# A change to a kernel

A Trainium2 kernel in raw Bass. Each change is traced through the code before it is run; then its result is given, and at the end why.

## The inputs

From the reference program:

~~~python
kernel_name = 'mk_conv_preact_d2_conv_nchw1024_r2_dc38d5'
_drawn_inputs = setup_inputs
def setup_inputs(seed: int=0):
    np.random.seed(seed)
    _w = jnp.asarray
    def _rec_inputs():
        import jax
        import jax.numpy as jnp
        _gk = jax.random.key(seed)
        x = -0.000125 + 0.9999 * jax.random.normal(jax.random.fold_in(_gk, 1), (8, 512, 32, 32), jnp.float32)
        return x
    x = _rec_inputs()
    def _L0_conv_setup():
        import jax, jax.numpy as jnp
        import numpy as np
        CS = 5
        PAD = CS // 2
        EPS = 1e-12
        key = jax.random.key(seed)
        k1, k2, k3 = jax.random.split(key, 3)
        B, C, H, W = (8, 512, 32, 32)
        OC, INC = (512, C + CS * CS)
        feature = jax.random.normal(k1, (B, C, H, W), dtype=jnp.float32)
        conv_w = jax.random.normal(k2, (OC, INC), dtype=jnp.float32) * 0.02
        conv_b = jax.random.normal(k3, (OC,), dtype=jnp.float32) * 0.02
        return {'feature': feature, 'conv_w': conv_w, 'conv_b': conv_b}
    _L0_conv_all = _L0_conv_setup()
    _L0_conv_in = {k: v for k, v in _L0_conv_all.items() if k in ('conv_w', 'conv_b')}
    del _L0_conv_all
    def _L1_conv_setup():
        import jax, jax.numpy as jnp
        import numpy as np
        K = 5
        PAD = K // 2
        EPS = 1e-12
        key = jax.random.key(seed)
        k1, k2, k3 = jax.random.split(key, 3)
        b, c, h, w = (8, 512, 32, 32)
        out_ch = 512
        feature = jax.random.normal(k1, (b, c, h, w), dtype=jnp.float32)
        conv_w = jax.random.normal(k2, (out_ch, c + K * K), dtype=jnp.float32) * 0.02
        conv_b = jax.random.normal(k3, (out_ch,), dtype=jnp.float32) * 0.02
        return {'feature': feature, 'conv_w': conv_w, 'conv_b': conv_b}
    _L1_conv_all = _L1_conv_setup()
    _L1_conv_in = {k: v for k, v in _L1_conv_all.items() if k in ('conv_w', 'conv_b')}
    del _L1_conv_all
    return {'x': x, 'L0_conv_conv_w': _L0_conv_in['conv_w'], 'L0_conv_conv_b': _L0_conv_in['conv_b'], 'L1_conv_conv_w': _L1_conv_in['conv_w'], 'L1_conv_conv_b': _L1_conv_in['conv_b']}
def setup_inputs(seed=0):
    import zlib
    import numpy as np
    out = dict(_drawn_inputs(seed))
    spreads = {}
    factors = {'L0_conv_conv_b': 4.569, 'L1_conv_conv_b': 4.788}
    for name, (base, spread) in spreads.items():
        noise = np.random.default_rng([zlib.crc32(name.encode()), seed]).standard_normal(out[name].shape)
        drawn = base * np.exp(spread * noise) if base else spread * noise
        out[name] = jnp.asarray(drawn.astype(out[name].dtype))
    for name, factor in factors.items():
        out[name] = (out[name] * factor).astype(out[name].dtype)
    return out
~~~

## The kernel

This version passes the check below. Parts that the changes do not touch are left out, as marked.

~~~python
from contextlib import ExitStack
import concourse.bass as bass
from concourse import mybir
ALU = mybir.AluOpType
ACT = mybir.ActivationFunctionType
AX = mybir.AxisListType
F32 = mybir.dt.float32
F16 = mybir.dt.float16
I32 = mybir.dt.int32
P = 128
HALF = 512
BATCHES, LAYERS = 8, 2
UNITS = BATCHES * LAYERS
TEAM = 4
RING = 4
XRING = 5
V_SCALE = 256.0
W_SCALE = 1024.0
def unit_layer(u):
    return u // TEAM % LAYERS
def unit_batch(u):
    return u // (LAYERS * TEAM) * TEAM + u % TEAM
ORDER = [(unit_layer(u), unit_batch(u)) for u in range(UNITS)]
assert sorted(ORDER) == [(l, b) for l in range(LAYERS) for b in range(BATCHES)]
def build(nc, x, w0, b0, w1, b1, out):
    B, C, HI, WI = x.shape
    PIX = HI * WI
    KT = C // P
    CI = w0.shape[1]
    S = 5
    R = S // 2
    NS = S * S
    GROUP = C // 32
    TR, TC = 8, 16
    DOWN, ACROSS = HI // TR, WI // TC
    BLOCKS = DOWN * ACROSS
    BR, BC = TR + 2 * R, TC + 2 * R
    BAND = BR * BC
    PAIRS = DOWN
    REACH = 2 * R * BC + S
    CENTRE = R * BC + R
    SPAN = HALF // WI
    PW = WI + 2 * R
    PSZ = PW * (HI + 2 * R)
    RN_ROW = NS
    BACK = NS + 1
    NROWS = BACK + NS
    HALVES = 2
    FOLD = BLOCKS // HALVES
    H_PART = 64
    FRAME = (HI // HALVES + 2 * R) * PW
    HALF_PSZ = PSZ // HALVES
    QUARTERS = 4
    QROWS = HI // QUARTERS
    QPIX = QROWS * WI
    QRUN = QROWS * PW
    QPARTS = NS * QUARTERS
    B_PITCH = PSZ
    A_PITCH = S * (B_PITCH + PW) - 1
    ROWS_SZ = (NS + 1) * PSZ + S * A_PITCH
    WL_PITCH = BLOCKS * BAND + 4
    HL_PITCH = TC * (WL_PITCH + 1) - BC
    GSZ = TR * HL_PITCH + TC
    HELD = TC + R
    GROUPS = 2 * KT
    BANKS = 5
    BN = 6
# ... lines 68 to 73 left out
    with ctx:
        def sb(name, shape, dt):
            return ctx.enter_context(nc.sbuf_tensor(name, shape, dt))
        def ps(name, shape, dt):
            return ctx.enter_context(nc.psum_tensor(name, shape, dt))
        def sem(name):
            return ctx.enter_context(nc.semaphore(name))
        band_dram = nc.dram_tensor("band_dram", (2, GSZ), F32)
        rows_dram = nc.dram_tensor("rows_dram", (2, ROWS_SZ), F32)
# ... lines 83 to 105 left out
        mv = sb("mv", [P, KT, 2], F32)
# ... lines 107 to 110 left out
        gtmp = sb("gtmp", [P, KT], F32)
# ... lines 112 to 119 left out
        wup = sb("wup", [P, LAYERS, KT], F32)
# ... lines 121 to 123 left out
        w_raw = [a[:, 0:KT * CI].rearrange("p (t n) -> p t n", t=KT) for a in (
            w_raw0,
            xs[:, XRING - 1, :, :].rearrange("p t n -> p (t n)"))]
        conv_ps = ps("conv_ps", [P, BANKS, HALF], F32)
        gram_ps = ps("gram_ps", [P, 2, HALF], F32)
        turn_ps = ps("turn_ps", [P, HALF], F32)
        const_step = sem("const_step")
        w_in = [[sem(f"w_in{l}_{m}") for m in range(KT)] for l in range(LAYERS)]
        bias_in = [sem(f"bias_in{l}") for l in range(LAYERS)]
        x_in = [[sem(f"x_in{q}_{t}") for t in range(KT)] for q in range(XRING)]
        x_out = [sem(f"x_out{t}") for t in range(KT)]
        w_step = sem("w_step")
        w_scaled = sem("w_scaled")
        w_scaled_act = sem("w_scaled_act")
        w_turned = sem("w_turned")
        w_high = sem("w_high")
# ... lines 140 to 165 left out
        CONSTS = 10
        BN_STEPS = KT + KT + 2
        GN_STEPS = 11
        RN_STEPS = 8
        CORR_STEPS = 5
        VOL_PARTS = 3
        W_STEPS = KT + 5
        W_HIGHS = KT + 2
        W_LOWS = KT + 1
        def wait(eng, s, value):
            if value > 0:
                eng.wait_ge(s, value)
        def ring_slot(b):
            return b % XRING
        def valid(u):
            return 0 <= u < UNITS
        def image(a):
            return a.rearrange("p (h w) -> p h w", w=WI)
        def framed(a):
            return a.rearrange("p (h w) -> p h w", w=PW)
        def held_rows(p):
            return max(p * TR - R, 0), min((p + 1) * TR + R, HI)
        def gram_at(u, p):
            return conv_ps[:, p, :] if u == 0 else gram_ps[:, p % 2, :]
        def w_turned_at(l, n):
            if l == 0:
                return gram_ps[:, n % KT, :] if n % KT < 2 else conv_ps[:, 6 - n, :]
            return gram_ps[:, n % 2, :]
        def conv_turn(u, g):
            return (GROUPS - 2) * u + min(g, BANKS)
        def conv_at(u, g):
            if g in IN_GRAM:
                return gram_ps[:, g - BANKS, :]
            return conv_ps[:, (conv_turn(u, g) + PAIRS) % BANKS, :]
        def bank_user(u, g):
            u, g = divmod(conv_turn(u, g) - BANKS, GROUPS - 2)
            return GROUPS * u + (g if g < BANKS else GROUPS - 1)
        def turn_at(k):
            return 3 if k < 7 else 4
        def held(u):
            return 6 if u < 6 else 4
        def v2_at(u, t):
            return w_raw0[:, (t - 2) * PIX:(t - 1) * PIX] if u < 2 and t >= 2 else v2[:, t % 2, :]
        def v2_free(u, t):
            if u < 2:
                return KT * (u - 1) + t + 1
            return KT + t + 1 if u == 2 and t < 2 else KT * u + t - 1
        STEADY = 3
        SLOTS = UNITS + 1
        NORM_AT = 2
        W1_MAX_SLOT, W1_SLOT = 2, 3
        W1_AT = {4: (0, 1), 5: (2, 3), 6: (4,)}
        V2_ON_POOL = (0, 1, 2)
        EARLY = 2
        WARM = 22
        IN_GRAM = (BANKS, BANKS + 1)
        def first_group(k):
            return min(max(7 * k - 1, GROUPS * (k - 1)), GROUPS * UNITS)
        def group_of(k, j):
            i = first_group(k) + j
            return divmod(i, GROUPS) if i < first_group(k + 1) else None
        def views_of_rows(eng, k):
            eng.wait_ge(rows_out, 64 * (k + 1))
            wait(eng, corr_step, CORR_STEPS * k)
            arrived = mirror_in if k >= EARLY else first_mirror_in
            base = k % 2 * ROWS_SZ
            run = QRUN - 2 * R
            quarters = [QRUN, QUARTERS]
            eng.dma_start(mirror[:, 0:run],
                           bass.AP(rows_dram, base + (NS + 1) * PSZ, [[B_PITCH + PW, NS], quarters, [1, run]])
                           ).then_inc(arrived, 16)
            eng.dma_start(rn_own[:, 0:run],
                           bass.AP(rows_dram, base + RN_ROW * PSZ + R * PW + R, [[0, NS], quarters, [1, run]])
                           ).then_inc(arrived, 16)
            eng.dma_start(own[:, 0:run],
                           bass.AP(rows_dram, base + R * PW + R, [[PSZ, NS], quarters, [1, run]])
                           ).then_inc(arrived, 16)
        def views_of_lengths(eng, k):
            eng.wait_ge(rows_out, 64 * (k + 1))
            wait(eng, corr_step, CORR_STEPS * k)
            run = QRUN - 2 * R
            for c in range(QUARTERS):
                eng.dma_start(rn_far[c:QPARTS:QUARTERS, 0:run],
                               bass.AP(rows_dram, k % 2 * ROWS_SZ + RN_ROW * PSZ + c * QRUN, [[1, S], [PW, S], [1, run]])
                               ).then_inc(mirror_in, 16)
        def volume_in(eng, k):
            eng.wait_ge(corr_step, CORR_STEPS * (k + 1))
            wait(eng, conv, GROUPS * (k - 1))
            for at, part in ((0, 0), (32, 1), (64, 0)):
                eng.dma_start(vol[at:at + NS, k % 2, :].rearrange("s (q n) -> s q n", q=QUARTERS),
                               corr_h[:, part, :]).then_inc(vol_in, 16)
        def wait_views(eng, k):
            if k < EARLY:
                eng.wait_ge(first_mirror_in, 16 * 3 * (k + 1))
            eng.wait_ge(mirror_in, 16 * (QUARTERS * (k + 1) + 3 * max(k + 1 - EARLY, 0)))
        block = ctx.enter_context(nc.Block())
        @block.sync
        def _(sp):
            def load(b):
                for t in range(KT):
                    sp.dma_start(xs[:, ring_slot(b), t, :], x_v[b, :, t, :]).then_inc(x_in[ring_slot(b)][t], 16)
            def load_weights(l):
                for m in range(KT):
                    sp.dma_start(w_raw[l][:, m, :], weights[l][m * P:(m + 1) * P, :]).then_inc(w_in[l][m], 16)
            def load_bias(l):
                with nc.allow_non_contiguous_dma(reason="512 bias values, once"):
                    sp.dma_start(bias[:, l, :], biases[l].rearrange("(t p) -> p t", p=P)).then_inc(bias_in[l], 16)
            def tiles_out(u, tiles):
                if valid(u) and unit_layer(u) == 1:
                    b = unit_batch(u)
                    for t in tiles:
                        sp.wait_ge(x_sum, GROUPS * u + 2 * t + 2)
                        sp.dma_start(out_v[b, :, t, :], xs[:, ring_slot(b), t, :]).then_inc(x_out[t], 16)
            def tiles_in(u):
                b = unit_batch(u) + XRING if valid(u) and unit_layer(u) == 1 else BATCHES
                if b < BATCHES:
                    for t in range(KT):
                        sp.wait_ge(x_out[t], 16 * (b - XRING + 1))
                        sp.dma_start(xs[:, ring_slot(b), t, :], x_v[b, :, t, :]).then_inc(x_in[ring_slot(b)][t], 16)
# ... lines 285 to 297 left out
            def rows_to_dram(k):
                sp.wait_ge(rows_a, k + 1)
                wait(sp, corr_step, CORR_STEPS * (k - 1))
                base = k % 2 * ROWS_SZ
                for h in range(HALVES):
                    top = base + h * HALF_PSZ
                    at, n = h * H_PART, slice(h * (FRAME - HALF_PSZ), h * (FRAME - HALF_PSZ) + HALF_PSZ)
                    sp.dma_start(bass.AP(rows_dram, top, [[PSZ, NS + 1], [1, HALF_PSZ]]),
                                 rows[at:at + NS + 1, n]).then_inc(rows_out, 16)
                    sp.dma_start(bass.AP(rows_dram, top + (NS + 1) * PSZ, [[A_PITCH, S], [B_PITCH, S], [1, HALF_PSZ]]),
                                 rows[at + BACK:at + NROWS, n]).then_inc(rows_out, 16)
# ... lines 309 to 326 left out
            for k in range(STEADY, SLOTS):
# ... lines 328 to 333 left out
                tiles_out(k - 1, (0,))
                if k == W1_SLOT:
                    sp.wait_ge(w_turned, LAYERS * (KT + 1))
                    load(TEAM)
# ... lines 338 to 341 left out
        def _(pool):
            pool.memset(avg[:, :], 1.0 / GROUP).then_inc(const_step, 1)
            pool.memset(ident[:, :], 0.0).then_inc(const_step, 1)
            pool.wait_ge(const_step, 2)
            avg_v = avg[:, :].rearrange("p (g c) -> p g c", c=GROUP)
            pool.affine_select(out=avg_v, in_=avg_v, compare_op=ALU.is_ge, fill=0.0, base=0,
                               pattern=[[-GROUP, P // GROUP], [0, GROUP]], channel_multiplier=1
                               ).then_inc(const_step, 1)
            pool.affine_select(out=ident[:, :], in_=ident[:, :], compare_op=ALU.not_equal, fill=1.0, base=0,
                               pattern=[[-1, P]], channel_multiplier=1).then_inc(const_step, 1)
            pool.wait_ge(const_step, 4)
            pool.affine_select(out=avg_v, in_=avg_v, compare_op=ALU.is_ge, fill=0.0, base=GROUP - 1,
                               pattern=[[GROUP, P // GROUP], [0, GROUP]], channel_multiplier=-1
                               ).then_inc(const_step, 1)
            pool.memset(rows[:, :], 0.0).then_inc(const_step, 1)
            pool.memset(band[:, :, :], 0.0).then_inc(const_step, 1)
            pool.memset(vol[:, :, :], 0.0).then_inc(const_step, 1)
            pool.memset(wvol[:, :, :], 0.0).then_inc(const_step, 1)
            pool.memset(nbr[:, :, NROWS:H_PART], 0.0).then_inc(const_step, 1)
            def scaled_weights(l):
                pool.wait_ge(w_step, W_STEPS * (l + 1))
                for m in range(KT if l else 2):
                    pool.tensor_scalar(w_raw[l][:, m, :], w_raw[l][:, m, :], wup[:, l, m:m + 1], 1.0,
                                       ALU.mult, ALU.mult).then_inc(w_scaled, 1)
            def half_weights(l):
                for t in range(KT):
                    pool.wait_ge(w_high, W_HIGHS * l + t + 1)
                    pool.tensor_scalar(whh[:, l, t, :], wh[:, l, t, :], 0.5, 1.0, ALU.mult, ALU.mult
                                       ).then_inc(w_half, 1)
            def double_tiles(u, tiles):
                pool.wait_ge(gn_step, GN_STEPS * (u + 1))
                for t in tiles:
                    wait(pool, low, v2_free(u, t))
                    pool.tensor_scalar(v2_at(u, t), xs[:, ring_slot(unit_batch(u)), t, :],
                                       affine[:, 1, 0, t:t + 1], affine[:, 1, 1, t:t + 1], ALU.mult, ALU.add
                                       ).then_inc(twice, 1)
            scaled_weights(0)
            double_tiles(0, range(KT))
            double_tiles(1, range(KT))
            views_of_lengths(pool, 0)
            volume_in(pool, 0)
            double_tiles(2, range(KT))
            views_of_lengths(pool, 1)
            volume_in(pool, 1)
            for k in range(EARLY, UNITS):
                if k == W1_MAX_SLOT:
                    scaled_weights(1)
                if k == W1_SLOT:
                    half_weights(1)
                views_of_rows(pool, k)
                views_of_lengths(pool, k)
                volume_in(pool, k)
        @block.tensor
        def _(pe):
            pe.wait_ge(const_step, CONSTS)
            def average(u):
                pe.wait_ge(bn_step, BN_STEPS * (u + 1))
                if u > 1:
                    pe.wait_ge(rows_a, u - 1)
                pe.matmul(turn_ps[:, 0:2 * KT], avg[:, :], mv[:, :, :].rearrange("p t s -> p (t s)"),
                          start=True, stop=True).then_inc(group_avg, 1)
            def product(u, p, c, t, part):
                r0, r1 = held_rows(p)
                c0 = 0 if c == 0 else WI - HELD
                at = c * HALF // 2
                return pe.matmul(gram_at(u, p)[:, at:at + HELD * (r1 - r0)],
                                 strips[:, t, c, p * P:(p + 1) * P],
                                 image(opnd[:, u % RING, part, t, :])[:, r0:r1, c0:c0 + HELD],
                                 start=(t == 0 and part == 0 and (u > 0 or c == 0)),
                                 stop=(t == KT - 1 and part == 1 and (u > 0 or c == 1)))
            def first_products():
                for t in range(KT):
                    pe.wait_ge(high, t + 1)
                    pe.wait_ge(stripped, t + 1)
                    pe.wait_ge(low, t + 1)
                    for p in range(PAIRS):
                        for c in range(ACROSS):
                            for part in range(2):
                                last = product(0, p, c, t, part)
                        if t == KT - 1:
                            last.then_inc(gram, 1)
            def products(u, p):
                if p == 0:
                    pe.wait_ge(high, KT * (u + 1))
                    pe.wait_ge(low, KT * (u + 1))
                    pe.wait_ge(stripped, KT * (u + 1))
                pe.wait_ge(band_sb, PAIRS * u + p - 1)
                if u > 1 and p < 2:
                    pe.wait_ge(relu, GROUPS * (u - 2) + BANKS + p + 1)
                if u == W1_SLOT + 1:
                    pe.wait_ge(w_low, W_LOWS * LAYERS)
                for c in range(ACROSS):
                    for t in range(KT):
                        for part in range(2):
                            last = product(u, p, c, t, part)
                last.then_inc(gram, 1)
            def turn_weights(l, n):
                pe.wait_ge(w_scaled_act, 2)
                pe.wait_ge(w_scaled, KT * l + 2)
                bank = w_turned_at(l, n)
                if l == 0 and n == KT:
                    pe.wait_ge(w_low, 1)
                if l == 1:
                    pe.wait_ge(relu, GROUPS * (W1_SLOT - 1) + BANKS + 2)
                if l == 1:
                    pe.wait_ge(band_sb, PAIRS * (W1_SLOT + 1))
                    pe.wait_ge(w_low, W_LOWS + max(n - 1, 0))
                for m in range(KT):
                    cols = slice(n * P, (n + 1) * P) if n < KT else slice(C, CI)
                    last = pe.transpose(bank[0:cols.stop - cols.start, m * P:(m + 1) * P],
                                        w_raw[l][:, m, cols], ident[:, :])
                last.then_inc(w_turned, 1)
            def turn(u):
                pe.wait_ge(rn_step, RN_STEPS * (u + 1))
                pe.wait_ge(gn_step, GN_STEPS * min(u + 1, UNITS - 1) + 1)
                both = nbr[:, :, :].rearrange("p (i h) n -> p i (h n)", h=HALVES)
                for i in range(FOLD):
                    at = i % ACROSS * TC
                    last = pe.transpose(image(turn_ps[0:H_PART + NROWS, :])[:, i // ACROSS * TR:(i // ACROSS + 1) * TR,
                                                                              at:at + TC],
                                        both[:, i, 0:H_PART + NROWS], ident[:, :])
                last.then_inc(turned, 1)
            def channels(u, g):
                l, m, n = unit_layer(u), g // 2, g % 2
                if g in IN_GRAM:
                    wait(pe, band_sb, PAIRS * min(u + 2, UNITS) - 2 + g - BANKS + 1)
                    wait(pe, relu, GROUPS * (u - 1) + g + 1)
                else:
                    wait(pe, relu, bank_user(u, g) + 1)
                if u == 0 and g < BANKS:
                    wait(pe, band_sb, g)
                for t in range(KT):
                    for w, part in ((wh, 0), (wl, 0), (whh, 1)):
                        pe.matmul(conv_at(u, g), w[:, l, t, m * P:(m + 1) * P],
                                  opnd[:, u % RING, part, t, n * HALF:(n + 1) * HALF],
                                  start=(t == 0 and w is wh), stop=False)
            def volume(u, g):
                l, m, n = unit_layer(u), g // 2, g % 2
                if g == 0:
                    pe.wait_ge(vol_in, 16 * VOL_PARTS * (u + 1))
                    if u == 0:
                        pe.wait_ge(w_low, W_LOWS)
                        pe.wait_ge(w_high, W_HIGHS)
                pe.matmul(conv_at(u, g), wvol[0:96, l, m * P:(m + 1) * P],
                          vol[0:96, u % 2, n * HALF:(n + 1) * HALF], start=False, stop=True).then_inc(conv, 1)
            def volumes(u, g):
                if g == held(u):
                    for h in range(g):
                        volume(u, h)
                if g >= held(u):
                    volume(u, g)
            def whole_group(u, g):
                channels(u, g)
                volumes(u, g)
            for n in range(KT + 1):
                turn_weights(0, n)
            average(0)
            pe.wait_ge(gn_step, 1)
            for i in range(WARM):
                pe.matmul(turn_ps[:, :], vol[:, 0, 0:P], vol[:, 1, 0:HALF], start=True, stop=True)
            pe.wait_ge(w_low, KT)
            pe.wait_ge(w_half, KT)
            first_products()
            for g in range(2):
                channels(0, g)
            average(1)
            for g in range(2, 4):
                channels(0, g)
            turn(0)
            channels(0, 4)
            for p in range(PAIRS):
                products(1, p)
            whole_group(0, 5)
            whole_group(0, 6)
            average(2)
            whole_group(0, 7)
            for g in range(2):
                channels(1, g)
            turn(1)
            for g in range(2, 4):
                channels(1, g)
            for p in range(PAIRS):
                products(2, p)
                if p == 1:
                    average(3)
            whole_group(1, 4)
            whole_group(1, 5)
            whole_group(1, 6)
            whole_group(1, 7)
            whole_group(2, 0)
            turn(2)
            for g in range(1, 4):
                whole_group(2, g)
            for k in range(STEADY, SLOTS):
                if valid(k):
                    for p in range(PAIRS):
                        products(k, p)
                        if p == 1 and valid(k + 1):
                            average(k + 1)
                for j in range(GROUPS):
                    for n in W1_AT.get(j, ()) if k == W1_SLOT else ():
                        turn_weights(1, n)
                    job = group_of(k, j)
# ... lines 545 to 547 left out
                    if u == TEAM and g == 0:
                        pe.wait_ge(w_low, W_LOWS * LAYERS)
                        pe.wait_ge(w_half, KT * LAYERS)
                    channels(u, g)
                    if j == turn_at(k) and valid(k):
                        turn(k)
                    volumes(u, g)
        @block.scalar
        def _(act):
            act.wait_ge(const_step, CONSTS)
            act.activation(carrier[:, 0:1], ident[:, 0:1], ACT.Sqrt)
            def high_weights(l, n):
                act.wait_ge(w_turned, (KT + 1) * l + n + 1)
                if n < KT:
                    act.activation(wh[:, l, n, :], w_turned_at(l, n), ACT.Copy).then_inc(w_high, 1)
                    if l == 0:
                        act.wait_ge(w_high, n + 1)
                        act.activation(whh[:, l, n, :], wh[:, l, n, :], ACT.Copy, scale=0.5).then_inc(w_half, 1)
                    return
                for at in (0, 32):
                    act.activation(wvol[at:at + NS, l, :], w_turned_at(l, n)[0:NS, :], ACT.Copy
                                   ).then_inc(w_high, 1)
            def deviations(u):
                act.wait_ge(gn_step, GN_STEPS * u + 4)
                act.activation(gstd[:, :], gvar[:, :], ACT.Sqrt).then_inc(gn_root, 1)
            def norm_tile(u, t):
                if t == 0:
                    act.wait_ge(gn_step, GN_STEPS * (u + 1))
                act.activation(opnd[:, u % RING, 0, t, :], xs[:, ring_slot(unit_batch(u)), t, :], ACT.Identity,
                               bias=affine[:, 0, 1, t:t + 1], scale=affine[:, 0, 0, t:t + 1]).then_inc(high, 1)
            def double_tile(u, t):
                wait(act, low, v2_free(u, t))
                act.activation(v2_at(u, t), xs[:, ring_slot(unit_batch(u)), t, :], ACT.Identity,
                               bias=affine[:, 1, 1, t:t + 1], scale=affine[:, 1, 0, t:t + 1]).then_inc(twice, 1)
            def band_out_of_psum(u, p):
                act.wait_ge(gram, PAIRS * u + p + 1)
                if p == 0:
                    wait(act, band_out, 16 * PAIRS * u)
                r0, r1 = held_rows(p)
                bp, gp = band[:, p, :], gram_at(u, p)
                dst = bass.AP(bp.tensor, bp.offset + (r0 - (p * TR - R)) * BC + R,
                              [list(bp.ap[0]), [BAND - R, ACROSS], [BC, r1 - r0], [1, HELD]])
                src = bass.AP(gp.tensor, gp.offset,
                              [list(gp.ap[0]), [HALF // 2, ACROSS], [HELD, r1 - r0], [1, HELD]])
                act.activation(dst, src, ACT.Copy).then_inc(band_sb, 1)
            def lengths(u):
                act.wait_ge(rn_step, RN_STEPS * u + 1)
                act.activation(nrm[:, :], nsq[:, :], ACT.Sqrt).then_inc(rn_root, 1)
            def rows_out_of_psum(u):
                act.wait_ge(turned, u + 1)
                wait(act, rows_out, 64 * u)
                act.activation(framed(rows[:, :])[:, R:R + HI // HALVES, R:R + WI],
                               image(turn_ps[0:H_PART + NROWS, :]), ACT.Copy).then_inc(rows_a, 1)
            def rectified(u, g):
                l, m = unit_layer(u), g // 2
                if g == 0:
                    act.wait_ge(bias_in[l], 16)
                act.wait_ge(conv, GROUPS * u + g + 1)
                wait(act, x_sum, GROUPS * u + g - 1)
                act.activation(act_out[:, g % 2, :], conv_at(u, g), ACT.Relu,
                               bias=bias[:, l, m:m + 1], scale=wdown[:, l, m:m + 1]).then_inc(relu, 1)
            act.wait_ge(w_step, W_STEPS)
            for m in range(2, KT):
                act.activation(w_raw[0][:, m, :], w_raw[0][:, m, :], ACT.Copy, scale=wup[:, 0, m:m + 1]
                               ).then_inc(w_scaled_act, 1)
            for n in range(KT + 1):
                high_weights(0, n)
            deviations(0)
            for t in range(KT):
                norm_tile(0, t)
            for p in range(PAIRS):
                band_out_of_psum(0, p)
            deviations(1)
            norm_tile(1, 0)
            lengths(0)
            for t in range(1, KT):
                norm_tile(1, t)
            rows_out_of_psum(0)
            for p in range(PAIRS):
                band_out_of_psum(1, p)
            for g in range(3):
                rectified(0, g)
            deviations(2)
            rectified(0, 3)
            norm_tile(2, 0)
            lengths(1)
            rectified(0, 4)
            norm_tile(2, 1)
            rectified(0, 5)
            norm_tile(2, 2)
            rectified(0, 6)
            norm_tile(2, 3)
            rectified(0, 7)
            rows_out_of_psum(1)
            for p in range(PAIRS):
                band_out_of_psum(2, p)
            deviations(3)
            norm_tile(3, 0)
            double_tile(3, 0)
            for g in range(5):
                rectified(1, g)
            norm_tile(3, 1)
            double_tile(3, 1)
            rectified(1, 5)
            lengths(2)
            norm_tile(3, 2)
            double_tile(3, 2)
            rectified(1, 6)
            rows_out_of_psum(2)
            norm_tile(3, 3)
            double_tile(3, 3)
            rectified(1, 7)
            for k in range(STEADY, SLOTS):
                if valid(k):
                    band_out_of_psum(k, 0)
                    if valid(k + 1):
                        deviations(k + 1)
                    band_out_of_psum(k, 1)
                    if valid(k + 1):
                        norm_tile(k + 1, 0)
                    band_out_of_psum(k, 2)
                    band_out_of_psum(k, 3)
                    if valid(k + 1):
                        double_tile(k + 1, 0)
                        norm_tile(k + 1, 1)
                        double_tile(k + 1, 1)
                for j in range(GROUPS):
                    for n in W1_AT.get(j, ()) if k == W1_SLOT else ():
                        high_weights(1, n)
                    if j in (1, 2) and valid(k + 1):
                        norm_tile(k + 1, j + 1)
                        double_tile(k + 1, j + 1)
                    if j == NORM_AT and valid(k):
                        lengths(k)
                    if j == turn_at(k) and valid(k):
                        rows_out_of_psum(k)
                    job = group_of(k, j)
                    if job is not None:
                        u, g = job
                        if g == held(u):
                            for h in range(g):
                                rectified(u, h)
                        if g >= held(u):
                            rectified(u, g)
        @block.vector
        def _(dve):
            def stats_tile(u, t):
                b = unit_batch(u)
                if unit_layer(u) == 0:
                    dve.wait_ge(x_in[ring_slot(b)][t], 16 * (b // XRING + 1))
                else:
                    dve.wait_ge(x_sum, GROUPS * (u - TEAM) + 2 * t + 2)
                for h in range(2):
                    last = dve.bn_stats(stats[:, t, h, :], xs[:, ring_slot(b), t, h * HALF:(h + 1) * HALF])
                last.then_inc(bn_step, 1)
            def stats_done(u):
                base = BN_STEPS * u
                wait(dve, group_avg, u)
                dve.wait_ge(bn_step, base + KT)
                for t in range(KT):
                    dve.bn_aggr(mv[:, t, :], stats[:, t, :, :].rearrange("p h s -> p (h s)")).then_inc(bn_step, 1)
                dve.wait_ge(bn_step, base + 2 * KT)
                dve.tensor_tensor(gtmp[:, :], mv[:, :, 0], mv[:, :, 0], ALU.mult).then_inc(bn_step, 1)
                dve.wait_ge(bn_step, base + 2 * KT + 1)
                dve.tensor_tensor(mv[:, :, 1], mv[:, :, 1], gtmp[:, :], ALU.add).then_inc(bn_step, 1)
            def unit_affine(u):
                base = GN_STEPS * u
                dve.wait_ge(group_avg, u + 1)
                dve.tensor_copy(gmv[:, :, :].rearrange("p t s -> p (t s)"), turn_ps[:, 0:2 * KT]
                                ).then_inc(gn_step, 1)
                dve.wait_ge(gn_step, base + 1)
                dve.tensor_tensor(gtmp[:, :], gmv[:, :, 0], gmv[:, :, 0], ALU.mult).then_inc(gn_step, 1)
                dve.wait_ge(gn_step, base + 2)
                dve.tensor_tensor(gvar[:, :], gmv[:, :, 1], gtmp[:, :], ALU.subtract).then_inc(gn_step, 1)
                dve.wait_ge(gn_step, base + 3)
                dve.tensor_scalar(gvar[:, :], gvar[:, :], 0.0, 1e-5, ALU.max, ALU.add).then_inc(gn_step, 1)
                dve.wait_ge(gn_root, u + 1)
                dve.reciprocal(grs[:, :], gstd[:, :]).then_inc(gn_step, 1)
                dve.wait_ge(gn_step, base + 5)
                dve.tensor_tensor(gtmp[:, :], grs[:, :], grs[:, :], ALU.mult).then_inc(gn_step, 1)
                dve.wait_ge(gn_step, base + 6)
                dve.tensor_tensor(gtmp[:, :], gtmp[:, :], gvar[:, :], ALU.mult).then_inc(gn_step, 1)
                dve.wait_ge(gn_step, base + 7)
                dve.tensor_scalar(gtmp[:, :], gtmp[:, :], -0.5, 1.5, ALU.mult, ALU.add).then_inc(gn_step, 1)
                dve.wait_ge(gn_step, base + 8)
                wait(dve, high, KT * u)
                dve.scalar_tensor_tensor(out=affine[:, 0, 0, :], in0=grs[:, :], scalar=V_SCALE, in1=gtmp[:, :],
                                         op0=ALU.mult, op1=ALU.mult).then_inc(gn_step, 1)
                dve.wait_ge(gn_step, base + 9)
                dve.scalar_tensor_tensor(out=affine[:, 0, 1, :], in0=gmv[:, :, 0], scalar=-1.0,
                                         in1=affine[:, 0, 0, :], op0=ALU.mult, op1=ALU.mult).then_inc(gn_step, 1)
                dve.wait_ge(gn_step, base + 10)
                dve.tensor_scalar(affine[:, 1, :, :], affine[:, 0, :, :], 2.0, None, ALU.mult).then_inc(gn_step, 1)
            def low_tile(u, t):
                dve.wait_ge(high, KT * u + t + 1)
                dve.wait_ge(twice, KT * u + t + 1)
                dve.scalar_tensor_tensor(out=opnd[:, u % RING, 1, t, :], in0=opnd[:, u % RING, 0, t, :], scalar=-2.0,
                                         in1=v2_at(u, t), op0=ALU.mult, op1=ALU.add).then_inc(low, 1)
            def strip_tile(u, t):
                wait(dve, gram, PAIRS * u)
                dve.wait_ge(high, KT * u + t + 1)
                dve.tensor_copy(strips[:, t, :, :].rearrange("p c (h w) -> p c h w", w=TC),
                                opnd[:, u % RING, 0, t, :].rearrange("p (h c w) -> p c h w", c=ACROSS, w=TC)
                                ).then_inc(stripped, 1)
            def correlation(k):
                base = CORR_STEPS * k
                o, m, far, near = (framed(a[:, :])[:, :, 0:WI] for a in (own, mirror, rn_far, rn_own))
                total = image(corr[:, :])
                wait_views(dve, k)
                dve.tensor_tensor(m, m, near, ALU.mult).then_inc(corr_step, 1)
                dve.tensor_tensor(o, o, far, ALU.mult).then_inc(corr_step, 1)
                dve.wait_ge(corr_step, base + 2)
                dve.tensor_tensor(total, o, m, ALU.add).then_inc(corr_step, 1)
                dve.wait_ge(corr_step, base + 3)
                wait(dve, vol_in, 16 * VOL_PARTS * k)
                dve.tensor_scalar(corr_h[:, 0, :], corr[:, :], V_SCALE / 2, None, ALU.mult).then_inc(corr_step, 1)
                dve.wait_ge(corr_step, base + 4)
                dve.scalar_tensor_tensor(out=corr_h[:, 1, :], in0=corr[:, :], scalar=V_SCALE / 2,
                                         in1=corr_h[:, 0, :], op0=ALU.mult, op1=ALU.subtract).then_inc(corr_step, 1)
            def neighbours(k):
                base = RN_STEPS * k
                dve.wait_ge(skew_in, 32 * (k + 1))
                dve.tensor_scalar(nsq[:, :], skew[:, :, CENTRE], (V_SCALE * 1e-12) ** 2, None, ALU.max
                                  ).then_inc(rn_step, 1)
                dve.wait_ge(rn_root, k + 1)
                dve.reciprocal(rn0[:, :], nrm[:, :]).then_inc(rn_step, 1)
                dve.wait_ge(rn_step, base + 2)
                dve.tensor_tensor(rtmp[:, :], rn0[:, :], rn0[:, :], ALU.mult).then_inc(rn_step, 1)
                dve.wait_ge(rn_step, base + 3)
                dve.tensor_tensor(rtmp[:, :], rtmp[:, :], nsq[:, :], ALU.mult).then_inc(rn_step, 1)
                dve.wait_ge(rn_step, base + 4)
                dve.tensor_scalar(rtmp[:, :], rtmp[:, :], -0.5, 1.5, ALU.mult, ALU.add).then_inc(rn_step, 1)
                dve.wait_ge(rn_step, base + 5)
                wait(dve, turned, k)
                dve.tensor_tensor(nbr[:, :, RN_ROW], rn0[:, :], rtmp[:, :], ALU.mult).then_inc(rn_step, 1)
                dve.wait_ge(rn_step, base + 6)
                sk, n = skew[:, :, :], nbr[:, :, :]
                scale = bass.AP(n.tensor, n.offset + RN_ROW, [list(n.ap[0]), [H_PART, BLOCKS], [0, S], [0, S]])
                for at, first, step_ in ((0, 0, 1), (BACK, REACH - 1, -1)):
                    src = bass.AP(sk.tensor, sk.offset + first,
                                  [list(sk.ap[0]), [REACH, BLOCKS], [step_, S], [step_ * BC, S]])
                    dst = bass.AP(n.tensor, n.offset + at, [list(n.ap[0]), [H_PART, BLOCKS], [S, S], [1, S]])
                    dve.tensor_tensor(dst, src, scale, ALU.mult).then_inc(rn_step, 1)
            def scale_weights(l):
                base = W_STEPS * l
                for m in range(KT):
                    dve.wait_ge(w_in[l][m], 16)
                    dve.tensor_reduce(wmax[:, l, m:m + 1], w_raw[l][:, m, :], AX.X, ALU.max,
                                      apply_absolute_value=True).then_inc(w_step, 1)
                dve.wait_ge(w_step, base + KT)
                dve.tensor_scalar(wmax[:, l, :], wmax[:, l, :], 2.0 ** -100, 2.0 ** 100, ALU.max, ALU.min
                                  ).then_inc(w_step, 1)
                dve.wait_ge(w_step, base + KT + 1)
                bits = wmax[:, l, :].bitcast(I32)
                dve.tensor_scalar(bits, bits, 0x7F800000, None, ALU.bitwise_and).then_inc(w_step, 1)
                dve.wait_ge(w_step, base + KT + 2)
                dve.tensor_scalar(wmax[:, l, :], wmax[:, l, :], 1.0 / W_SCALE, None, ALU.mult).then_inc(w_step, 1)
                dve.wait_ge(w_step, base + KT + 3)
                dve.reciprocal(wup[:, l, :], wmax[:, l, :]).then_inc(w_step, 1)
                dve.tensor_scalar(wdown[:, l, :], wmax[:, l, :], 1.0 / V_SCALE, None, ALU.mult).then_inc(w_step, 1)
            def low_weights(l, n):
                if n < KT:
                    dve.wait_ge(w_high, W_HIGHS * l + n + 1)
                    dve.tensor_tensor(wl[:, l, n, :], w_turned_at(l, n), wh[:, l, n, :], ALU.subtract
                                      ).then_inc(w_low, 1)
                    return
                dve.wait_ge(w_high, W_HIGHS * (l + 1))
                dve.tensor_tensor(wvol[64:64 + NS, l, :], w_turned_at(l, n)[0:NS, :], wvol[0:NS, l, :],
                                  ALU.subtract).then_inc(w_low, 1)
            def added(u, g):
                m, n = g // 2, g % 2
                xt = xs[:, ring_slot(unit_batch(u)), m, n * HALF:(n + 1) * HALF]
                dve.wait_ge(relu, GROUPS * u + g + 1)
                dve.tensor_tensor(xt, xt, act_out[:, g % 2, :], ALU.add).then_inc(x_sum, 1)
            scale_weights(0)
            stats_tile(0, 0)
            stats_tile(0, 1)
            low_weights(0, 0)
            stats_tile(0, 2)
            stats_tile(0, 3)
            stats_done(0)
            low_weights(0, 1)
            unit_affine(0)
            low_weights(0, 2)
            low_weights(0, 3)
            for t in range(KT):
                strip_tile(0, t)
                low_tile(0, t)
            low_weights(0, KT)
            for t in range(KT):
                stats_tile(1, t)
            stats_done(1)
            unit_affine(1)
            neighbours(0)
            for t in range(KT):
                strip_tile(1, t)
                low_tile(1, t)
            for t in range(KT):
                stats_tile(2, t)
            stats_done(2)
            correlation(0)
            for t in range(KT):
                stats_tile(3, t)
            for g in range(2):
                added(0, g)
            unit_affine(2)
            stats_done(3)
            added(0, 2)
            added(0, 3)
            neighbours(1)
            for t in range(KT):
                strip_tile(2, t)
                low_tile(2, t)
                added(0, 4 + t)
            scale_weights(1)
            correlation(1)
            unit_affine(3)
            for g in range(3):
                added(1, g)
            strip_tile(3, 0)
            low_tile(3, 0)
            for g in range(3, 5):
                added(1, g)
            neighbours(2)
            strip_tile(3, 1)
            low_tile(3, 1)
            added(1, 5)
            strip_tile(3, 2)
            low_tile(3, 2)
            added(1, 6)
            strip_tile(3, 3)
            low_tile(3, 3)
            added(1, 7)
            for t in range(KT):
                stats_tile(4, t)
            stats_done(4)
            for k in range(STEADY, SLOTS):
                if valid(k + 1):
                    unit_affine(k + 1)
                if valid(k - 1):
                    correlation(k - 1)
# ... lines 889 to 892 left out
                for j in range(GROUPS):
                    for n in W1_AT.get(j, ()) if k == W1_SLOT else ():
                        low_weights(1, n)
                    if j == NORM_AT and valid(k):
# ... lines 897 to 902 left out
                    if valid(k + 2):
                        for t in {4: (0, 1), 5: (2,), 6: (3,)}.get(j, ()):
                            stats_tile(k + 2, t)
                        if j == 6:
                            stats_done(k + 2)
                    job = group_of(k, j)
                    if job is not None:
                        u, g = job
                        if g == held(u):
                            for h in range(g):
                                added(u, h)
                        if g >= held(u):
                            added(u, g)
_INS = ['x', 'L0_conv_conv_w', 'L0_conv_conv_b', 'L1_conv_conv_w', 'L1_conv_conv_b']
def kernel(**inputs):
# ... lines 918 to 923 left out
    for name in _INS:
        a = _np.ascontiguousarray(inputs[name])
        arrays[f"in_{name}_dram"] = a
        args.append(nc.dram_tensor(f"in_{name}_dram", a.shape, _mybir.dt.from_np(a.dtype), kind="ExternalInput").ap())
    x = arrays["in_x_dram"]
    out = nc.dram_tensor("out_0_dram", x.shape, _mybir.dt.from_np(x.dtype), kind="ExternalOutput").ap()
    build(nc, *args, out)
    r = _run(nc, [arrays], core_ids=[0])
    return r.results[0]["out_0_dram"]
~~~

## The check

Each version is built for the chip and then run in the instruction-level simulator with its race detector on. The run must end, and the outputs must be finite and agree with the reference within bounds. A version can fail by a data race, a semaphore race, a deadlock, NaN or inf, wrong values, a read of memory that it has not written, or a refusal by the build. The simulator fills memory that was never written with NaN and refuses most reads of bytes that still belong to an earlier tile.

## Change 1, to the kernel above

~~~diff
--- before.py
+++ after.py
@@ -375,6 +375,7 @@
                     pool.tensor_scalar(v2_at(u, t), xs[:, ring_slot(unit_batch(u)), t, :],
                                        affine[:, 1, 0, t:t + 1], affine[:, 1, 1, t:t + 1], ALU.mult, ALU.add
                                        ).then_inc(twice, 1)
+            pool.tensor_tensor(gtmp[:, :], mv[:, :, 0], mv[:, :, 0], ALU.mult).then_inc(const_step, 1)
             scaled_weights(0)
             double_tiles(0, range(KT))
             double_tiles(1, range(KT))
~~~

### Trace

1. The diff has one hunk. In the gpsimd block, after the ten constant-building instructions and the helper definitions, and before `scaled_weights(0)`, it adds `pool.tensor_tensor(gtmp[:, :], mv[:, :, 0], mv[:, :, 0], ALU.mult).then_inc(const_step, 1)`. It touches SBUF buffers `gtmp` ([P, KT] F32) and `mv` ([P, KT, 2] F32, read with step 2), and semaphore `const_step`. No PSUM, no loop, no unit index.

2. Legality. Both inputs and the output lie in SBUF: `mv = sb("mv", ...)`, `gtmp = sb("gtmp", ...)`. Shapes are [128, 4] for each. The Trainium skill's GPSIMD page lists `tensor_tensor` as a Pool operation and forbids PSUM only, so the operand kinds are legal. No space grows.

3. Who writes `mv` before this read? The only printed writer is the Vector engine. In `stats_done(u)`: `dve.bn_aggr(mv[:, t, :], ...).then_inc(bn_step, 1)` for four t, then `dve.tensor_tensor(mv[:, :, 1], mv[:, :, 1], gtmp[:, :], ALU.add)`. For u = 0 this comes after `scale_weights(0)`, four `stats_tile(0, t)` and `low_weights(0, 0)`, so after x and weight loads.

4. What holds the Pool instruction back? Pool's waits before it are `pool.wait_ge(const_step, 2)` and `pool.wait_ge(const_step, 4)`. Both concern Pool's own memsets and selects. The first `bn_step`-related wait that Pool meets is indirect, `pool.wait_ge(gn_step, GN_STEPS * (u + 1))` in `double_tiles`, which comes later, as does `pool.wait_ge(w_step, W_STEPS * (l + 1))` in `scaled_weights`. So nothing orders the new read after `bn_aggr`.

5. Is the opposite order given, Pool's read before `bn_aggr`'s write? The direct way would be a DVE wait on `const_step`. In the printed DVE code no function waits on `const_step`: `scale_weights(0)` waits on `w_in`, `stats_tile` on `x_in`, `stats_done` on `bn_step`, `low_weights(0, 0)` on `w_high >= 1`.

6. That last wait reaches further. `high_weights(0, 0)` on ACT follows `act.wait_ge(const_step, CONSTS)`, and `pe.wait_ge(const_step, CONSTS)` precedes the transposes. CONSTS is 10: two memsets, two selects, one select, then five memsets give 2+2+1+5 = 10. The new instruction adds an eleventh increment, so ten can be reached without it if the ten complete first.

7. Could another chain close it? `turn_weights(0, n)` has `pe.wait_ge(w_scaled, KT * l + 2)`, so w_scaled >= 2. These two increments come from Pool's `scaled_weights(0)`, issued after the new instruction. Then PE transposes, `w_turned`, ACT `high_weights(0, 0)`, `w_high`, DVE `low_weights(0, 0)`, then `stats_done(0)`. So the new instruction precedes, in Pool's queue, an instruction whose completion DVE awaits before writing `mv` and `gtmp`.

8. Whether that queue order counts as completion matters. The GPSIMD page says core k takes its share of instruction N+1 as soon as it finishes its share of N, and completion needs all eight cores. Each core therefore has finished the new multiply's share before its share of `scaled_weights`, and w_scaled rises only after every core is done. So DVE's first write of `mv` and of `gtmp` follows the multiply, on this chain. The access is ordered: read first, write second.

9. The order found puts the read of `mv` before any write of it. What do those bytes hold? `const_step` memsets cover avg, ident, rows, band, vol, wvol, nbr; not `mv`. Lines left out near 107-123 are allocations by their neighbours, and the DVE code is the only printed writer. So all 128 x 4 words of `mv[:, :, 0]` are unwritten, which the simulator fills with NaN.

10. Consequence: is it NaN spreading or the read itself? The product goes to `gtmp`. In `stats_done(0)` `gtmp` is overwritten whole by `dve.tensor_tensor(gtmp[:, :], mv[:, :, 0], ...)` before its first read, so no NaN would reach an output. The failing act is the read of memory never written, met on every schedule, because the chain in step 7 forbids DVE's write from coming first.

11. Semaphore check. `const_step` ends at 11. Waits at 2 and 4 are met by earlier increments; the wait for 10 by PE and ACT could in principle count the eleventh in place of a late memset. By step 8 the Pool completes in order per core, so ten are the first ten. No wait asks for an exact value, so no deadlock follows.

12. Weighing. The race is closed by `pe.wait_ge(w_scaled, KT * l + 2)`, and the semaphore question is weaker. The certain fault is the multiply on uninitialised `mv`, whose NaN operands the simulator meets first. The forecast is a failure by a read of never-written memory, with NaN on the way as the nearest other label.

Verdict before the run: it reads memory that it has not written, or goes out of bounds (chance of passing: 4 in 100).

### Result

The version read memory that it had not written, or went out of bounds.

~~~text
RuntimeError: Attempt to read data for sbuf tensor mv (id: 29) accessed memory that's uninitialized
~~~

## Trying a fix

Steps 9 and 10 found it: the message's `mv` (its id 29 is only the tensor's number) is the new Pool multiply's input. The repair tried here orders the multiply after unit 0's four `bn_aggr` writes, past `scaled_weights(0)`, on which those writes depend.

~~~diff
--- before.py
+++ after.py
@@ -376,6 +376,7 @@
                                        affine[:, 1, 0, t:t + 1], affine[:, 1, 1, t:t + 1], ALU.mult, ALU.add
                                        ).then_inc(twice, 1)
-            pool.tensor_tensor(gtmp[:, :], mv[:, :, 0], mv[:, :, 0], ALU.mult).then_inc(const_step, 1)
             scaled_weights(0)
+            pool.wait_ge(bn_step, 2 * KT)
+            pool.tensor_tensor(gtmp[:, :], mv[:, :, 0], mv[:, :, 0], ALU.mult).then_inc(bn_step, 1)
             double_tiles(0, range(KT))
             double_tiles(1, range(KT))
@@ -709,5 +710,6 @@
                     dve.bn_aggr(mv[:, t, :], stats[:, t, :, :].rearrange("p h s -> p (h s)")).then_inc(bn_step, 1)
                 dve.wait_ge(bn_step, base + 2 * KT)
-                dve.tensor_tensor(gtmp[:, :], mv[:, :, 0], mv[:, :, 0], ALU.mult).then_inc(bn_step, 1)
+                if u > 0:
+                    dve.tensor_tensor(gtmp[:, :], mv[:, :, 0], mv[:, :, 0], ALU.mult).then_inc(bn_step, 1)
                 dve.wait_ge(bn_step, base + 2 * KT + 1)
                 dve.tensor_tensor(mv[:, :, 1], mv[:, :, 1], gtmp[:, :], ALU.add).then_inc(bn_step, 1)
~~~

At `bn_step` 8 all four `bn_aggr` writes are complete, so Pool squares real means. Its increment makes 9, the count for which DVE already waits before it reads `gtmp`, and `BN_STEPS` stays 10. Unit 0's DVE multiply is skipped, so nothing else writes `gtmp` then. `scaled_weights(0)` runs first, so `w_scaled` can release DVE and no cycle forms. The remaining risk is a count on `bn_step` now shared by two engines, but each increment follows a wait. Chance of passing: 92 in 100.

The patched version passed the check.

The run confirms that the multiply reads written bytes at its new place and that `bn_step` balances; no chip ran the patched version. The patch cures the fault. It gives up the line's early place and unit 0's multiply on DVE, which now waits for Pool. A Pool memset of `mv`, waited for, could keep the early place, but would square zeros. Neither hunk was tested alone.

## Why change 1 failed

The rule that decides comes from the check: a read like this Pool multiply's of SBUF that was never written is refused, even if the result is overwritten unread. Before the change, the printed readers of `mv` waited on `bn_step`.

A chip would likely not be harmed (not run): `stats_done(0)` overwrites `gtmp` whole before any read, and by the Trainium skill's GPSIMD page `w_scaled` also orders the stray write ahead. Only the checker objects.

The trace in hindsight. The forecast was right. Step 9 decided it, resting on steps 4 and 7, which hold. Step 9's remark that the left-out lines near `mv` are allocations is a guess; the message bears it out as far as an unwritten `mv` is concerned. Step 11's view of the eleventh `const_step` increment is not tested: the failing run stopped at the read, and the patched version moves that increment to `bn_step`.

To carry over. When an instruction is added at the head of an engine's stream, find for each input the first write and the wait that orders the read after it; a result that is overwritten unread does not excuse a read of unwritten SBUF in this check.
